# Rebalancing of the expert-tile phase: per-expert scaling, bias placement and the residual add moved between the vector, scalar and GpSimd engines

A Trainium2 kernel in raw Bass, reviewed for correctness before it was run.

## The reference

~~~python
import numpy as np
import jax
import jax.numpy as jnp
def _softmax(x, axis=-1):
    return jax.nn.softmax(x, axis=axis)
def _gelu(x):
    return jax.nn.gelu(x, approximate=True)
def _silu(x):
    return jax.nn.silu(x)
def _sigmoid(x):
    return jax.nn.sigmoid(x)
def _layernorm(x, axis=-1, eps=1e-05):
    m = jnp.mean(x, axis=axis, keepdims=True)
    v = jnp.var(x, axis=axis, keepdims=True)
    return (x - m) / jnp.sqrt(v + eps)
def _scatter_add(tgt, idx, src, axis=0):
    return tgt.at[idx].add(src)
def _segment_sum(src, seg, n):
    return jax.ops.segment_sum(src, seg, n)
kernel_name = 'mk_adj_ffn_d1_adj_r2_4bbfe2'
def setup_inputs(seed: int=0):
    np.random.seed(seed)
    _w = jnp.asarray
    def _rec_inputs():
        import jax
        import jax.numpy as jnp
        _gk = jax.random.key(seed)
        x = -0.0002928 + 1 * jax.random.normal(jax.random.fold_in(_gk, 1), (16, 512, 128), jnp.float32)
        _w = (1.0 + jnp.arange(512, dtype=jnp.float32)) ** (-0.5)
        _w = _w / _w.mean()
        _pij = jnp.clip(0.015625 * _w[:, None] * _w[None, :], 0.0, 1.0)
        _a = jax.random.uniform(jax.random.fold_in(_gk, 2), (16, 512, 512)) < _pij
        _a = jnp.logical_or(_a, jnp.swapaxes(_a, -1, -2))
        _a = jnp.logical_or(_a, jnp.eye(512, dtype=bool))
        _af = _a.astype(jnp.float32)
        _af = _af * jax.random.uniform(jax.random.fold_in(_gk, 3), (16, 512, 512), jnp.float32, 0.05, 1)
        adj = _af
        return (x, adj)
    x, adj = _rec_inputs()
    def _L0_gnn_setup():
        import jax, jax.numpy as jnp
        import numpy as np
        LN_EPS = 1e-05
        key = jax.random.key(seed)
        k1, k2, k3, k4 = jax.random.split(key, 4)
        B, N, F, O = (8, 1024, 128, 128)
        x = jax.random.normal(k1, (B, N, F), dtype=jnp.float32)
        adj = jax.random.uniform(k2, (B, N, N), dtype=jnp.float32)
        gamma = jnp.ones((F,), jnp.float32)
        beta = jnp.zeros((F,), jnp.float32)
        W_self = jax.random.normal(k3, (F, O), dtype=jnp.float32) * (1.0 / np.sqrt(F))
        W_neigh = jax.random.normal(k4, (F, O), dtype=jnp.float32) * (1.0 / np.sqrt(F))
        return {'x': x, 'adj': adj, 'gamma': gamma, 'beta': beta, 'W_self': W_self, 'W_neigh': W_neigh}
    _L0_gnn_all = _L0_gnn_setup()
    _L0_gnn_in = {k: v for k, v in _L0_gnn_all.items() if k in ('gamma', 'beta', 'W_self', 'W_neigh')}
    del _L0_gnn_all
    def _L0_ffn_setup():
        import jax, jax.numpy as jnp
        import numpy as np
        D_MODEL = 128
        EXPERT_DIM = 256
        NUM_EXPERTS = 8
        TOP_K = 2
        SEQ_LEN = 1024
        BATCH = 2
        key = jax.random.key(seed)
        ks = jax.random.split(key, 8)
        s = 0.02
        x = jax.random.normal(ks[0], (SEQ_LEN, BATCH, D_MODEL), dtype=jnp.float32)
        Wg = jax.random.normal(ks[1], (D_MODEL, NUM_EXPERTS), dtype=jnp.float32) * s
        bg = jax.random.normal(ks[2], (NUM_EXPERTS,), dtype=jnp.float32) * s
        bias = jnp.zeros((NUM_EXPERTS,), dtype=jnp.float32)
        W1 = jax.random.normal(ks[3], (NUM_EXPERTS, D_MODEL, EXPERT_DIM), dtype=jnp.float32) * s
        b1 = jax.random.normal(ks[4], (NUM_EXPERTS, EXPERT_DIM), dtype=jnp.float32) * s
        W2 = jax.random.normal(ks[5], (NUM_EXPERTS, EXPERT_DIM, D_MODEL), dtype=jnp.float32) * s
        b2 = jax.random.normal(ks[6], (NUM_EXPERTS, D_MODEL), dtype=jnp.float32) * s
        return {'x': x, 'Wg': Wg, 'bg': bg, 'bias': bias, 'W1': W1, 'b1': b1, 'W2': W2, 'b2': b2}
    _L0_ffn_all = _L0_ffn_setup()
    _L0_ffn_in = {k: v for k, v in _L0_ffn_all.items() if k in ('Wg', 'bg', 'bias', 'W1', 'b1', 'W2', 'b2')}
    del _L0_ffn_all
    return {'x': x, 'adj': adj, 'L0_gnn_gamma': _L0_gnn_in['gamma'], 'L0_gnn_beta': _L0_gnn_in['beta'], 'L0_gnn_W_self': _L0_gnn_in['W_self'], 'L0_gnn_W_neigh': _L0_gnn_in['W_neigh'], 'L0_ffn_Wg': _L0_ffn_in['Wg'], 'L0_ffn_bg': _L0_ffn_in['bg'], 'L0_ffn_bias': _L0_ffn_in['bias'], 'L0_ffn_W1': _L0_ffn_in['W1'], 'L0_ffn_b1': _L0_ffn_in['b1'], 'L0_ffn_W2': _L0_ffn_in['W2'], 'L0_ffn_b2': _L0_ffn_in['b2']}
def reference(x, adj, L0_gnn_gamma, L0_gnn_beta, L0_gnn_W_self, L0_gnn_W_neigh, L0_ffn_Wg, L0_ffn_bg, L0_ffn_bias, L0_ffn_W1, L0_ffn_b1, L0_ffn_W2, L0_ffn_b2):
    import jax
    import jax.numpy as jnp
    def _L0_gnn_ref(x, adj, gamma, beta, W_self, W_neigh):
        import jax, jax.numpy as jnp
        import numpy as np
        LN_EPS = 1e-05
        mu = jnp.mean(x, axis=-1, keepdims=True)
        var = jnp.mean(jnp.square(x - mu), axis=-1, keepdims=True)
        xn = (x - mu) * jax.lax.rsqrt(var + LN_EPS) * gamma + beta
        d_out = jnp.sum(adj, axis=1)
        d_in = jnp.sum(adj, axis=2)
        s_out = jnp.where(d_out != 0, jax.lax.rsqrt(d_out), 0.0)
        s_in = jnp.where(d_in != 0, jax.lax.rsqrt(d_in), 0.0)
        A_norm = s_out[:, :, None] * adj * s_in[:, None, :]
        eye = jnp.eye(adj.shape[1], dtype=adj.dtype)
        L = eye[None, :, :] - A_norm
        neighbor = jnp.einsum('bij,bjf->bif', L, xn)
        pre = xn @ W_self + neighbor @ W_neigh
        return jax.nn.softplus(pre)
    def _L0_ffn_ref(x, Wg, bg, bias, W1, b1, W2, b2):
        import jax, jax.numpy as jnp
        import numpy as np
        D_MODEL = 128
        EXPERT_DIM = 256
        NUM_EXPERTS = 8
        TOP_K = 2
        SEQ_LEN = 1024
        BATCH = 2
        x_flat = x.reshape(-1, D_MODEL)
        gate_logits = x_flat @ Wg + bg + bias
        topk_vals, topk_idx = jax.lax.top_k(gate_logits, TOP_K)
        topk_w = jax.nn.softmax(topk_vals, axis=-1)
        combine = (jax.nn.one_hot(topk_idx, NUM_EXPERTS, dtype=x.dtype) * topk_w[..., None]).sum(axis=1)
        h = jax.nn.relu(jnp.einsum('td,edh->teh', x_flat, W1) + b1)
        y = jnp.einsum('teh,ehd->ted', h, W2) + b2
        out = jnp.einsum('ted,te->td', y, combine)
        return out.reshape(x.shape)
    x = x + _L0_gnn_ref(_layernorm(x, axis=-1), adj, L0_gnn_gamma, L0_gnn_beta, L0_gnn_W_self, L0_gnn_W_neigh)
    x = x + _L0_ffn_ref(_layernorm(x, axis=-1), L0_ffn_Wg, L0_ffn_bg, L0_ffn_bias, L0_ffn_W1, L0_ffn_b1, L0_ffn_W2, L0_ffn_b2)
    return x
_drawn_inputs = setup_inputs
def setup_inputs(seed=0):
    import zlib
    import numpy as np
    out = dict(_drawn_inputs(seed))
    spreads = {'L0_gnn_gamma': (1.0, 0.2), 'L0_gnn_beta': (0.0, 0.1), 'L0_ffn_bias': (0.0, 0.426)}
    factors = {'L0_ffn_bg': 8.0, 'L0_ffn_W1': 2.902, 'L0_ffn_b1': 28.597, 'L0_ffn_b2': 5.932}
    for name, (base, spread) in spreads.items():
        noise = np.random.default_rng([zlib.crc32(name.encode()), seed]).standard_normal(out[name].shape)
        drawn = base * np.exp(spread * noise) if base else spread * noise
        out[name] = jnp.asarray(drawn.astype(out[name].dtype))
    for name, factor in factors.items():
        out[name] = (out[name] * factor).astype(out[name].dtype)
    return out
~~~

## The kernel before

This version passed the check below.

Parts that the change does not touch are left out, as marked.

~~~python
from contextlib import ExitStack
import concourse.bass as bass
from concourse import mybir
F32 = mybir.dt.float32
BF16 = mybir.dt.bfloat16
F16 = mybir.dt.float16
I32 = mybir.dt.int32
ALU = mybir.AluOpType
ACT = mybir.ActivationFunctionType
AX_X = mybir.AxisListType.X
RMAX = bass.bass_isa.ReduceOp.max
P = 128
EPS = 1e-5
def gnn_moe_kernel(nc, x, adj, gamma, beta, w_self, w_neigh, w_gate, b_gate, bias_gate, w1, b1, w2, b2, out):
    B, N, D = x.shape
    E, _, H = w1.shape
    T = N // P
    HC = H // P
    TOKENS = B * N
    PAIRS = [(a, b) for a in range(E) for b in range(a + 1, E)]
    NPAIR = len(PAIRS)
    REGION = TOKENS + P
    DUMMY = NPAIR * REGION
    FULL = TOKENS // P
    TILES = FULL + NPAIR
    ROW = D + 8
    SHIFT, RSTD, WA, TOKEN = D, D + 1, D + 2, D + 4
    SKIPPED = 1 << 20
    TURNS = B // 2
    assert N == T * P == 512 and D == P and E == 8 and B % 2 == 0 and HC == 2
    sorted_rows = nc.dram_tensor("sorted_rows", (DUMMY + P, ROW), F32, kind="Internal").ap()
    b1_parts = nc.dram_tensor("b1_parts", (3, E * H), BF16, kind="Internal").ap()
    b2_parts = nc.dram_tensor("b2_parts", (3, E * D), BF16, kind="Internal").ap()
# ... lines 34 to 36 left out
    with ExitStack() as ctx:
        def sb(name, shape, dt=F32):
            return ctx.enter_context(nc.sbuf_tensor(name, shape, dt))
        def pair_of(name, shape, dt=F32):
            return [sb(f"{name}{i}", shape, dt) for i in range(2)]
        def bank(name):
            return ctx.enter_context(nc.psum_tensor(name, [P, 512], F32))
        def sem(name):
            return ctx.enter_context(nc.semaphore(name))
# ... lines 46 to 166 left out
        yb = pair_of("yb", [P, D])
        yo = [sb(f"yo{i}", [P, D]) for i in range(4)]
        bank_a = [bank("bank_a0"), bank("bank_a1")]
        bank_x = bank("bank_x")
# ... lines 171 to 176 left out
        rank_p = bank_r[:, 0:T * NPAIR]
        bank_t, bank_h, bank_y = [bank_x, bank_z], bank_a, [bank_p, bank_g]
        consts_in, weights_in = sem("consts_in"), sem("weights_in")
        adj_in, x_in, xr_in = sem2("adj_in"), sem2("x_in"), sem2("xr_in")
        scattered = sem2("scattered")
        bias_out, bias_placed = sem("bias_out"), sem("bias_placed")
        pads_out = sem("pads_out")
        tile_loaded = [sem(f"tile_loaded{i}") for i in range(4)]
        stored = [sem(f"stored{i}") for i in range(4)]
        pool_c, dve_c, act_c, peak_ready = sem("pool_c"), sem("dve_c"), sem("act_c"), sem("peak_ready")
        var_ready, y_ready = sem("var_ready"), sem("y_ready")
        u_ready, ug_ready, xn_ready = sem("u_ready"), sem("ug_ready"), sem("xn_ready")
        xn_t_made, xn_t_ready = sem("xn_t_made"), sem("xn_t_ready")
        adj_t_made, adj_t_ready = sem("adj_t_made"), sem("adj_t_ready")
        deg_ready, degy_ready, sxn_ready = sem("deg_ready"), sem("degy_ready"), sem("sxn_ready")
        z_made, z_ready, p_made, p_ready = sem("z_made"), sem("z_ready"), sem("p_made"), sem("p_ready")
        g_made, pre_ready, lg_ready, sp_ready = sem("g_made"), sem("pre_ready"), sem("lg_ready"), sem("sp_ready")
        x1_ready, var2_ready, y2_ready, x2_ready = sem("x1_ready"), sem("var2_ready"), sem("y2_ready"), sem("x2_ready")
        x2_t_made, x2_t_ready = sem("x2_t_made"), sem("x2_t_ready")
        logits_made, logits_read, gap_ready, e_ready = sem("logits_made"), sem("logits_read"), sem("gap_ready"), sem("e_ready")
        row_ready, pick_ready, rank_made, slot_ready = sem("row_ready"), sem("pick_ready"), sem("rank_made"), sem("slot_ready")
        pay_ready, sdeg_ready, norm2_ready, dve9 = sem("pay_ready"), sem("sdeg_ready"), sem("norm2_ready"), sem("dve9")
        degc_ready, w_ready, counted = sem("degc_ready"), sem("w_ready"), sem("counted")
        dve1, dve2, dve3, dve4, dve5, dve6, dve7, dve8 = (sem(f"dve{i}") for i in range(1, 9))
        act1, act2, act3, act4 = (sem(f"act{i}") for i in range(1, 5))
        pool2, pool3 = sem("pool2"), sem("pool3")
        count_made, tab_steps, tab_ready, tab_t, tab_row = (
            sem("count_made"), sem("tab_steps"), sem("tab_ready"), sem("tab_t"), sem("tab_row"))
        w_placed, b_placed = sem("w_placed"), sem("b_placed")
        tn_ready, t_made, th_ready, tl_ready = sem("tn_ready"), sem("t_made"), sem("th_ready"), sem("tl_ready")
        h_made, hh_ready, hl_ready = sem("h_made"), sem("hh_ready"), sem("hl_ready")
        y_made, sum_ready, yb_ready, yo_ready = sem("y_made"), sem("sum_ready"), sem("yb_ready"), sem("yo_ready")
        class Item:
            def __init__(self, n, par, turn, slot):
                self.n, self.par, self.turn, self.slot = n, par, turn, slot
        def item(n, unroll=2):
            return Item(n, n % 2, n // unroll, n % unroll)
        def pipeline(eng, count, stages, step, unroll=2, between=None, begin=None):
            def at(i):
                return item(i, unroll) if 0 <= i < count else None
            peeled = -(-(stages - 1 + unroll) // unroll) * unroll
            for i in range(peeled):
                if begin and i % unroll == 0:
                    begin(i)
                step(*[at(i - j) for j in range(stages)])
                if between:
                    between(i)
            with eng.Fori(peeled // unroll, count // unroll) as turn:
                if begin:
                    begin(turn * unroll)
                for i in range(unroll):
                    step(*[Item(turn * unroll + (i - j), (i - j) % 2, turn + (i - j) // unroll, (i - j) % unroll)
                           for j in range(stages)])
            for i in range(count, count + stages - 1):
                if begin and i % unroll == 0:
                    begin(i)
                step(*[at(i - j) for j in range(stages)])
        def after(eng, signal, value):
            if not isinstance(value, int) or value > 0:
                eng.wait_ge(signal, value)
        def apart(eng, met, signal, value):
            if not isinstance(value, int):
                value = eng.to_reg(value)
            eng.wait_ge(*met)
            eng.wait_ge(signal, value)
        class Steps:
            def __init__(self, eng, own, n, per):
                self.eng, self.own, self.base, self.per, self.n = eng, own, n * per, per, 0
            def then(self, ins, met=None):
                self.n += 1
                assert self.n <= self.per
                ins.then_inc(self.own, 1)
                value = self.base + self.n
                yield
# ... lines 251 to 266 left out
        U = 4
        POOL_BLANK, POOL_ALL = 6, 19
        DVE_GATE, DVE_PEAK, DVE_BIAS, DVE_ALL = 2, 4, 4 + 12, 4 + 12 + 2
        ACT_W = 2
        PLACE = 2
        def expert_numbers(eng, i):
            first, count = i - PLACE, U
            if isinstance(i, int):
# ... lines 275 to 282 left out
        def _(sp_e):
# ... lines 284 to 289 left out
            def load_again(g):
                after(sp_e, x1_ready, g.n - 1)
                sp_e.dma_start(xr_s[g.par][:], x_v[g.n]).then_inc(xr_in[g.par], 16)
            def load(g0, g1):
                if g0:
                    load_graph(g0)
                if g1:
                    load_again(g1)
            def load_rest(i):
# ... lines 299 to 304 left out
                if i == 1:
                    b1_v = b1.rearrange("e h -> (e h)").rearrange("(p c) -> p c", p=P)
                    b2_v = b2.rearrange("e d -> (e d)").rearrange("(p c) -> p c", p=P)
                    for dst, src in ((w1f[:], w1.rearrange("e d h -> d e h")),
                                     (w2f[:], w2.rearrange("e (c h) d -> h e c d", h=P)),
                                     (bv[:, 0:NB1], b1_v), (bv[:, NB1:NB1 + NB2], b2_v)):
                        sp_e.dma_start(dst, src).then_inc(weights_in, 16)
                    sp_e.wait_ge(pool_c, POOL_BLANK)
                    sp_e.dma_start(sorted_rows[DUMMY:DUMMY + P, :], blank_rows[:]).then_inc(pads_out, 16)
            pipeline(sp_e, B, 2, load, between=load_rest)
            sp_e.wait_ge(pool_c, POOL_ALL)
            sp_e.wait_ge(dve_c, DVE_BIAS)
            sp_e.dma_start(b1_parts.rearrange("s (p c) -> p s c", p=P), bpart[:, :, 0:NB1]).then_inc(bias_out, 16)
            sp_e.dma_start(b2_parts.rearrange("s (p c) -> p s c", p=P), bpart[:, :, NB1:NB1 + NB2]).then_inc(bias_out, 16)
            sp_e.wait_ge(bias_out, 16 * 2)
            sp_e.dma_start(b_all[0:3, :, 0:H], b1_parts.rearrange("s (e h) -> s e h", e=E)).then_inc(bias_placed, 16)
            sp_e.dma_start(b_all[0:3, :, H:H + D], b2_parts.rearrange("s (e h) -> s e h", e=E)).then_inc(bias_placed, 16)
            sp_e.wait_ge(tab_ready, 2)
            for par in range(2):
                sp_e.wait_ge(scattered[par], 16 * T * TURNS)
            sp_e.wait_ge(pads_out, 16)
            def load_tile(g):
                row = sp_e.value_load(table[0:1, bass.ds(g.n, 1), 0], min_val=0, max_val=DUMMY)
                after(sp_e, tile_loaded[g.slot], 16 * g.turn)
                sp_e.wait_ge(tab_ready, 2)
                sp_e.dma_start(rows_in[:, bass.ds(g.n, 1), :].rearrange("p a d -> p (a d)"),
                               sorted_rows[bass.ds(row, P), :]).then_inc(tile_loaded[g.slot], 16)
            def pad(q):
                row = sp_e.value_load(pad_row[0:1, bass.ds(q, 1)], min_val=0, max_val=DUMMY)
                sp_e.dma_start(sorted_rows[bass.ds(row, P), :], blank_rows[:]).then_inc(pads_out, 16)
            for i in range(U):
                load_tile(item(i, U))
# ... lines 337 to 345 left out
            for i in range(U):
                sp_e.wait_ge(stored[i], 16 * (TILES // U))
        @block.gpsimd
        def _(pool):
            count = [0]
            def made(ins, wait=False):
                count[0] += 1
                ins.then_inc(pool_c, 1)
                if wait:
                    pool.wait_ge(pool_c, count[0])
            made(pool.memset(ident[:], 0.0), True)
            made(pool.affine_select(out=ident[:], in_=ident[:], compare_op=ALU.not_equal, fill=1.0, base=0,
# ... lines 358 to 363 left out
            def constants():
                made(pool.memset(step4[:], 2 * N))
                for par in range(2):
                    made(pool.memset(pay[par][:], 0.0))
                    made(pool.iota(tid[par][:], [[P, T]], base=par * N, channel_multiplier=1,
                                   allow_small_or_imprecise_dtypes=True))
                pool.wait_ge(pool_c, count[0])
                pool.memset(ones_pair[:], 1.0)
                pool.memset(zero_i[:], 0)
# ... lines 373 to 395 left out
            def affine(g):
# ... lines 397 to 402 left out
                pool.tensor_tensor(xn_s[g.par][:], xn_s[g.par][:], per_tile(beta_b[:], D),
                                   ALU.add).then_inc(xn_ready, 1)
            def residual(g):
                pool.wait_ge(sp_ready, g.n + 1)
                pool.wait_ge(xr_in[g.par], 16 * (g.turn + 1))
                after(pool, scattered[g.par], 16 * T * g.turn)
                pool.tensor_tensor(pay[g.par][:, :, 0:D], sp[g.par][:], xr_s[g.par][:], ALU.add).then_inc(x1_ready, 1)
                s = Steps(pool, pool2, g.n, 2)
                yield from s.then(pool.tensor_tensor(pay[g.par][:, :, TOKEN].bitcast(I32), tid[g.par][:], zero4[:], ALU.add))
                yield from s.then(pool.tensor_tensor(tid[g.par][:], tid[g.par][:], step4[:], ALU.add))
                s.close()
            def weights(g):
# ... lines 415 to 419 left out
                yield from s.then(pool.tensor_tensor(w[:, 5, :], w[:, 3, :], w[:, 4, :], ALU.mult))
                yield from s.then(pool.tensor_tensor(pay[g.par][:, :, WA], w[:, 2, :], w[:, 5, :], ALU.add))
                pool.tensor_tensor(pay[g.par][:, :, WA + 1], w[:, 1, :], w[:, 5, :],
                                   ALU.subtract).then_inc(pay_ready, 1)
                s.close()
            def scatter(g):
                n = g.n + 1 if isinstance(g.n, int) else pool.to_reg(g.n + 1)
                pool.wait_ge(pool_c, POOL_ALL)
                pool.wait_ge(pay_ready, n)
                pool.wait_ge(slot_ready, n)
                for t in range(T):
                    pool.indirect_dma_start(
                        sorted_rows[:, :], bass.IndirectOffsetOnAxis(ap=slot[g.par][:, t:t + 1], axis=0),
                        pay[g.par][:, t, :], None).then_inc(scattered[g.par], 16)
            def graphs(g0, g1, g2, g3):
                if g0:
                    affine(g0)
                if g3:
                    weave(weights(g3))
                    scatter(g3)
                if g1:
                    weave(residual(g1))
            def between(i):
                if i == 1:
                    pool.wait_ge(dve_c, DVE_PEAK)
                    pool.partition_all_reduce(peak_all[:], peak2[:], P, RMAX).then_inc(peak_ready, 1)
            constants()
            pool.wait_ge(consts_in, 16 * 7)
            pipeline(pool, B, 4, graphs, between=between)
            def rows_of(g):
                return rows_in[:, bass.ds(g.n, 1), :].rearrange("p a d -> p (a d)")
            def sum_experts(g):
                after(pool, stored[g.slot], 16 * g.turn)
                pool.wait_ge(pool_c, POOL_ALL)
                pool.wait_ge(yb_ready, g.n + 1)
                pool.tensor_tensor(yo[g.slot][:], ya[g.par][:], yb[g.par][:], ALU.add).then_inc(sum_ready, 1)
                pool.tensor_tensor(token[g.slot][:], rows_of(g)[:, TOKEN:TOKEN + 1].bitcast(I32), zero_i[:], ALU.add)
            def add_residual(g):
                apart(pool, (pool_c, POOL_ALL), sum_ready, g.n + 1)
                pool.tensor_tensor(yo[g.slot][:], yo[g.slot][:], rows_of(g)[:, 0:D], ALU.add).then_inc(yo_ready, 1)
            def store_rows(g):
                apart(pool, (pool_c, POOL_ALL), yo_ready, g.n + 1)
                pool.indirect_dma_start(
                    out_rows, bass.IndirectOffsetOnAxis(ap=token[g.slot][:], axis=0),
                    yo[g.slot][:], None, bounds_check=TOKENS - 1, oob_is_err=False).then_inc(stored[g.slot], 16)
            def tiles(g0, g1, g2):
                if g0:
                    sum_experts(g0)
                if g2:
                    store_rows(g2)
                if g1:
                    add_residual(g1)
            pipeline(pool, TILES, 3, tiles, unroll=U)
        @block.scalar
        def _(act):
            act.preload_act_table_set("natural_log_exp_and_others")
            def root(dst, src, n):
                act.activation(dst[1], src, ACT.Ln).then_inc(n[0], 1)
                act.wait_ge(n[0], n[1])
                return act.activation(dst[0], dst[1], ACT.Exp, scale=-0.5)
            def first_guess(g):
                act.wait_ge(var_ready, g.n + 1)
                r = rs[g.par]
                root((r[:, 1, :], r[:, 2, :]), r[:, 0, :], (act1, g.n + 1)).then_inc(y_ready, 1)
            def sum_rows(g):
                act.wait_ge(adj_in[g.par], 16 * (g.turn + 1))
                after(act, sdeg_ready, g.n - 1)
                for t in range(T):
                    last = act.activation(junk[:, t, :], adj_s[g.par][:, t, :], ACT.Copy,
                                          accum_out=deg[g.par][:, 0, t:t + 1])
                last.then_inc(deg_ready, 1)
            def evacuate(g, t):
                act.wait_ge(adj_t_made, T * g.n + t + 1)
                if t == 0:
                    after(act, z_made, g.n - 1)
                act.activation(adj_t[g.par][:, t, :], bank_a[t % 2][:], ACT.Copy,
                               accum_out=deg[g.par][:, 1, t:t + 1]).then_inc(adj_t_ready, 1)
            def degree_guess(g):
# ... lines 498 to 500 left out
            def xn_out(g):
                act.wait_ge(xn_t_made, g.n + 1)
                after(act, p_made, g.n - 1)
                act.activation(xn_t[g.par][:], bank_x[:], ACT.Copy).then_inc(xn_t_ready, 1)
            def scale_xn(g):
                act.wait_ge(sdeg_ready, g.n + 1)
                act.wait_ge(xn_ready, g.n + 1)
                after(act, z_made, g.n - 1)
                for t in range(T):
                    last = act.activation(sxn[g.par][:, t, :], xn_s[g.par][:, t, :], ACT.Copy,
                                          scale=s_deg[g.par][:, 0, t:t + 1])
                last.then_inc(sxn_ready, 1)
            def p_out(g):
                act.wait_ge(p_made, g.n + 1)
                after(act, pre_ready, g.n - 1)
                act.activation(p_s[g.par][:], bank_p[:], ACT.Copy).then_inc(p_ready, 1)
            def softplus(g):
                act.wait_ge(pre_ready, g.n + 1)
# ... lines 519 to 533 left out
            def x2_out(g):
                act.wait_ge(x2_t_made, g.n + 1)
                act.activation(x2_t[g.par][:], bank_x[:], ACT.Copy).then_inc(x2_t_ready, 1)
            def gate_exp(g):
                act.wait_ge(gap_ready, g.n + 1)
                after(act, pay_ready, g.n - 1)
                act.activation(e4[g.par][:], m4[g.par][:, 4, :], ACT.Exp).then_inc(e_ready, 1)
            def graphs(g0, g1, g2, g3, g4):
                if g1:
                    evacuate(g1, 3)
# ... lines 544 to 551 left out
                if g3:
                    second_guess(g3)
                if g0:
                    evacuate(g0, 0)
                    first_guess(g0)
                if g1:
                    xn_out(g1)
                if g3:
                    second_normalise(g3)
                if g0:
                    evacuate(g0, 1)
                if g3:
                    x2_out(g3)
                if g2:
                    softplus(g2)
                if g1:
                    scale_xn(g1)
                if g0:
                    evacuate(g0, 2)
            def between(i):
                if i == 3:
                    act.wait_ge(weights_in, 16 * 4)
                    act.wait_ge(dve_c, DVE_BIAS)
                    act.activation(w_all[:, :, 0, :], w1f[:], ACT.Copy,
                                   scale=scale_f[:, 0:1]).then_inc(act_c, 1)
                    act.activation(w_all[:, :, 2, :], w2f[:].rearrange("p e c d -> p e (c d)"), ACT.Copy,
                                   scale=scale_f[:, 1:2]).then_inc(act_c, 1)
            pipeline(act, B, 5, graphs, between=between)
            def normal_row(g):
                act.wait_ge(dve_c, DVE_ALL)
                act.wait_ge(tile_loaded[g.slot], 16 * (g.turn + 1))
                after(act, t_made, g.n - 1)
                row = rows_in[:, bass.ds(g.n, 1), :].rearrange("p a d -> p (a d)")
                act.activation(tn[g.par][:], row[:, 0:D], ACT.Identity, bias=row[:, SHIFT:SHIFT + 1],
                               scale=row[:, RSTD:RSTD + 1]).then_inc(tn_ready, 1)
            def lead_x(g):
                act.wait_ge(t_made, g.n + 1)
                act.activation(th[g.par][:], bank_t[g.par][:, 0:P], ACT.Copy).then_inc(th_ready, 1)
            def lead_h(g):
                act.wait_ge(h_made, g.n + 1)
                after(act, y_made, g.n - 1)
                act.activation(hh[g.par][:], bank_h[g.par][:], ACT.Relu).then_inc(hh_ready, 1)
            def scale_both(g):
                act.wait_ge(dve_c, DVE_ALL)
                act.wait_ge(y_made, g.n + 1)
                after(act, sum_ready, g.n - 1)
                row = rows_in[:, bass.ds(g.n, 1), :].rearrange("p a d -> p (a d)")
                act.activation(ya[g.par][:], bank_y[g.par][:, 0:D], ACT.Copy, scale=row[:, WA:WA + 1])
                act.activation(yb[g.par][:], bank_y[g.par][:, D:2 * D], ACT.Copy,
                               scale=row[:, WA + 1:WA + 2]).then_inc(yb_ready, 1)
            def tiles(g0, g1, g2, g3, g4, g5, g6):
                if g4:
                    lead_h(g4)
                if g2:
                    lead_x(g2)
                if g0:
                    normal_row(g0)
                if g6:
                    scale_both(g6)
            act.wait_ge(tab_ready, 2)
            pipeline(act, TILES, 7, tiles, unroll=U)
        @block.vector
        def _(dve):
            count = [0]
            def made(ins, wait=True):
                count[0] += 1
                ins.then_inc(dve_c, 1)
                if wait:
                    dve.wait_ge(dve_c, count[0])
            def newton(s, r, arg, y, t1, t2, dst):
                yield from s.then(dve.scalar_tensor_tensor(out=t1, in0=y, scalar=-0.5, in1=arg, op0=ALU.mult, op1=ALU.mult))
                yield from s.then(dve.tensor_tensor(t2, t1, y, ALU.mult))
                yield from s.then(dve.scalar_tensor_tensor(out=dst, in0=t2, scalar=1.5, in1=y, op0=ALU.add, op1=ALU.mult))
            def statistics(g):
                dve.wait_ge(x_in[g.par], 16 * (g.turn + 1))
                s = Steps(dve, dve1, g.n, 2)
                for t in range(T):
                    last = dve.bn_stats(st[g.par][:, t, :], x_s[g.par][:, t, :])
                    if t < T - 1:
                        yield
                yield from s.then(last, met=(pool_c, 1))
                for t in range(T):
                    last = dve.bn_aggr(mv[g.par][:, t, :], st[g.par][:, t, :])
                yield from s.then(last)
                s.close()
                dve.tensor_scalar(rs[g.par][:, 0, :], mv[g.par][:, :, 1], 1.0 + EPS, EPS * EPS,
                                  ALU.mult, ALU.add).then_inc(var_ready, 1)
            def normalise(g):
                dve.wait_ge(y_ready, g.n + 1)
# ... lines 641 to 686 left out
            def second_norm(g):
# ... lines 688 to 697 left out
                s.close()
                dve.tensor_scalar(rs2[g.par][:, 0, :], mv2[g.par][:, :, 1], EPS, None, ALU.add).then_inc(var2_ready, 1)
            def second_root(g):
                r = rs2[g.par]
# ... lines 702 to 739 left out
            def place(g):
# ... lines 741 to 746 left out
                s.close()
                dve.tensor_copy(slot[i][:], slot_f[i][:]).then_inc(slot_ready, 1)
            def graphs(g0, g1, g2, g3, g4):
                weave(g3 and second_norm(g3), g0 and statistics(g0))
                if g2:
# ... lines 752 to 802 left out
            def group(*instructions):
                for ins in instructions:
                    ins.then_inc(tab_steps, 1)
                tab[0] += len(instructions)
                dve.wait_ge(tab_steps, tab[0])
            group(dve.tensor_scalar(base_all[:], pair_base_all[:], float(P), None, ALU.mult),
                  dve.tensor_scalar(rest_no[:], tile_no[:], -float(FULL), float(REGION // P), ALU.add, ALU.mult),
                  dve.tensor_scalar(tile_row[:, 0:1], tile_no[:], float(P), None, ALU.mult))
            group(dve.tensor_scalar(rest_of[:], pair_base_all[:], rest_no[:], None, ALU.is_equal))
# ... lines 812 to 815 left out
            group(dve.tensor_copy(n_full[:], cnt_i[:, 1, :]))
            group(dve.tensor_tensor_scan(ends[:], ones_pair[:], n_full[:], 0.0, ALU.mult, ALU.add),
                  dve.scalar_tensor_tensor(out=rest_row[:], in0=n_full[:], scalar=float(P), in1=base_all[:],
                                           op0=ALU.mult, op1=ALU.add))
            group(dve.tensor_tensor(starts[:], ends[:], n_full[:], ALU.subtract),
                  dve.tensor_scalar(inside[:, 1, :], ends[:], tile_no[:], None, ALU.is_gt),
                  dve.tensor_tensor(prod[:, 1, :], rest_of[:], rest_row[:], ALU.mult))
            group(dve.tensor_scalar(inside[:, 0, :], starts[:], tile_no[:], None, ALU.is_le),
                  dve.scalar_tensor_tensor(out=row_of[:], in0=starts[:], scalar=-float(P), in1=base_all[:],
                                           op0=ALU.mult, op1=ALU.add))
            group(dve.tensor_tensor(inside[:, 2, :], inside[:, 0, :], inside[:, 1, :], ALU.mult))
            group(dve.tensor_tensor(inside[:, 3, :], inside[:, 2, :], rest_of[:], ALU.add),
                  dve.tensor_tensor(prod[:, 0, :], inside[:, 2, :], row_of[:], ALU.mult),
                  dve.tensor_copy(prod[:, 4, :], inside[:, 2, :]))
            group(dve.tensor_tensor(prod[:, 2, :], inside[:, 3, :], pair_a[:], ALU.mult),
                  dve.tensor_tensor(prod[:, 3, :], inside[:, 3, :], pair_b[:], ALU.mult),
                  dve.tensor_reduce(any_pair[:], inside[:, 3, :], AX_X, ALU.add))
            group(dve.tensor_reduce(vals[:], prod[:], AX_X, ALU.add),
                  dve.tensor_scalar(tile_row[:, 2:3], any_pair[:], -float(DUMMY), float(DUMMY), ALU.mult, ALU.add))
            group(dve.tensor_tensor(tile_row[:, 1:2], tile_row[:, 0:1], vals[:, 4:5], ALU.mult))
            group(dve.scalar_tensor_tensor(out=tile_row[:, 3:4], in0=tile_row[:, 1:2], scalar=vals[:, 0:1],
                                           in1=tile_row[:, 2:3], op0=ALU.add, op1=ALU.add))
            group(dve.tensor_tensor(vals[:, 1:2], tile_row[:, 3:4], vals[:, 1:2], ALU.add))
            dve.tensor_copy(tab_cols[:], vals[:, 1:4]).then_inc(tab_ready, 1)
            dve.wait_ge(tab_t, 1)
            dve.tensor_copy(table[:].rearrange("p n c -> p c n"), bank_z[0:1, 0:3 * P].rearrange("p (c n) -> p c n", c=3)).then_inc(tab_ready, 1)
            experts = {}
            def load_experts(n):
                experts.update(expert_numbers(dve, n))
            def place_weights(g):
                after(dve, y_made, g.n - (U - 1))
                for k, e in enumerate(experts[g.slot]):
                    dve.tensor_copy(w_two[g.slot][:, k].rearrange("p i h -> p (i h)"),
                                    w_all[:, bass.ds(e, 1), :, :].rearrange("p e i h -> p (e i h)"))
                    ins = dve.tensor_copy(b_two[g.slot][:, k], b_all[:, bass.ds(e, 1), :].rearrange("p e h -> p (e h)"))
                ins.then_inc(w_placed, 1)
            def rest_x(g):
                dve.wait_ge(th_ready, g.n + 1)
                dve.tensor_tensor(tl[g.par][:], bank_t[g.par][:, 0:P], th[g.par][:], ALU.subtract).then_inc(tl_ready, 1)
            def rest_h(g):
                dve.wait_ge(hh_ready, g.n + 1)
                dve.scalar_tensor_tensor(out=hl[g.par][:], in0=bank_h[g.par][:], scalar=0.0, in1=hh[g.par][:],
                                         op0=ALU.max, op1=ALU.subtract).then_inc(hl_ready, 1)
            def tiles(g0, g1, g2, g3, g4):
                if g2:
                    place_weights(g2)
                if g4:
                    rest_h(g4)
                if g2:
                    rest_x(g2)
            dve.wait_ge(tab_ready, 2)
            dve.wait_ge(bias_placed, 16 * 2)
            pipeline(dve, TILES, 5, tiles, unroll=U, begin=load_experts)
        @block.tensor
        def _(pe):
            pe.wait_ge(pool_c, POOL_BLANK)
            def turn_adj(g, t):
                if t == 0:
                    pe.wait_ge(adj_in[g.par], 16 * (g.turn + 1))
                after(pe, adj_t_ready, T * g.n + t - 1)
                for r in range(T):
                    last = pe.transpose(bank_a[t % 2][:, r * P:(r + 1) * P], adj_s[g.par][:, r, t * P:(t + 1) * P], ident[:])
                last.then_inc(adj_t_made, 1)
            def turn_xn(g):
                pe.wait_ge(xn_ready, g.n + 1)
                after(pe, xn_t_ready, g.n)
                after(pe, x2_t_ready, g.n - 2)
                for t in range(T):
                    last = pe.transpose(bank_x[:, t * P:(t + 1) * P], xn_s[g.par][:, t, :], ident[:])
                last.then_inc(xn_t_made, 1)
            def product(g):
# ... lines 887 to 933 left out
            def count_rest(g):
# ... lines 935 to 942 left out
                mm.then_inc(counted, 1)
            def graphs(g0, g1, g2, g3, g4, g5):
                if g4:
                    turn_x2(g4)
                    gate(g4)
                if g2:
                    own_part(g2)
                if g5:
                    count_rest(g5)
                if g1:
                    turn_adj(g1, 3)
                if g2:
                    product(g2)
                if g4:
                    count_before(g4)
                if g0:
                    turn_adj(g0, 0)
                if g1:
                    turn_xn(g1)
                if g2:
                    neighbour_part(g2)
# ... lines 964 to 966 left out
            def between(i):
                if i == 1:
                    pe.wait_ge(dve_c, DVE_GATE)
                    pe.wait_ge(pool_c, POOL_ALL)
                    pe.matmul(rank_p, p_row[:], pair_base[:].rearrange("p t q -> p (t q)"), start=True, stop=False,
                              skip_group_check=True)
            pipeline(pe, B, 6, graphs, between=between)
            pe.matmul(pair_cols(0, 1), zero_bf[:], pick[0][:, 0, :], start=False, stop=True,
                      skip_group_check=True).then_inc(count_made, 1)
            pe.wait_ge(tab_ready, 1)
            for c in range(3):
                mm = pe.matmul(bank_z[0:1, c * P:(c + 1) * P], tab_cols[:, c:c + 1], ident[:], start=True, stop=True)
            mm.then_inc(tab_t, 1)
            pe.wait_ge(tab_ready, 2)
            def turn_rows(g):
                pe.wait_ge(tn_ready, g.n + 1)
                after(pe, tl_ready, g.n - 1)
                pe.transpose(bank_t[g.par][:, 0:P], tn[g.par][:], ident[:]).then_inc(t_made, 1)
            def first_layer(g):
                pe.wait_ge(tl_ready, g.n + 1)
                pe.wait_ge(w_placed, g.n + 1)
                after(pe, hl_ready, g.n - 1)
                for k in range(2):
                    for c in range(HC):
                        o = bank_h[g.par][:, (k * HC + c) * P:(k * HC + c + 1) * P]
                        lead, rest = (w_two[g.slot][:, k, i, c * P:(c + 1) * P] for i in (0, 1))
                        pe.matmul(o, b_two[g.slot][:, k, c * P:(c + 1) * P], ones_bf[:], start=True, stop=False)
                        pe.matmul(o, rest, th[g.par][:], start=False, stop=False)
                        pe.matmul(o, lead, tl[g.par][:], start=False, stop=False)
                        mm = pe.matmul(o, lead, th[g.par][:], start=False, stop=True)
                mm.then_inc(h_made, 1)
            def second_layer(g):
                pe.wait_ge(hl_ready, g.n + 1)
                after(pe, yb_ready, g.n - 1)
                for k in range(2):
                    o = bank_y[g.par][:, k * D:(k + 1) * D]
                    pe.matmul(o, ones_bf[:], b_two[g.slot][:, k, H:H + D], start=True, stop=False)
                    for c in range(HC):
                        w_lead, w_rest = (w_two[g.slot][:, k, i, c * D:(c + 1) * D] for i in (2, 3))
                        lead, rest = (v[g.par][:, (k * HC + c) * P:(k * HC + c + 1) * P] for v in (hh, hl))
                        pe.matmul(o, rest, w_lead, start=False, stop=False)
                        pe.matmul(o, lead, w_rest, start=False, stop=False)
                        mm = pe.matmul(o, lead, w_lead, start=False, stop=(c == HC - 1))
                mm.then_inc(y_made, 1)
            def tiles(g0, g1, g2, g3, g4, g5):
                if g1:
                    turn_rows(g1)
                if g3:
                    first_layer(g3)
                if g5:
                    second_layer(g5)
            pipeline(pe, TILES, 6, tiles, unroll=U)
_INS = ["x", "adj", "L0_gnn_gamma", "L0_gnn_beta", "L0_gnn_W_self", "L0_gnn_W_neigh", "L0_ffn_Wg", "L0_ffn_bg",
        "L0_ffn_bias", "L0_ffn_W1", "L0_ffn_b1", "L0_ffn_W2", "L0_ffn_b2"]
def kernel(**inputs):
# ... lines 1022 to 1027 left out
    for name in _INS:
        a = _np.ascontiguousarray(inputs[name])
        arrays[f"in_{name}_dram"] = a
        args.append(nc.dram_tensor(f"in_{name}_dram", a.shape, _mybir.dt.from_np(a.dtype), kind="ExternalInput").ap())
    shape = inputs["x"].shape
    args.append(nc.dram_tensor("out_dram", shape, _mybir.dt.float32, kind="ExternalOutput").ap())
# ... lines 1034 to 1037 left out
~~~

## The change

The tile phase is rebalanced so that no engine carries both expert outputs. The vector engine scales expert A's output and adds the residual in one `scalar_tensor_tensor`, while the scalar engine scales expert B's output and copies expert B's biases. GpSimd then has one add and the token copy per tile, so its pipeline shrinks from three stages to two. New signals `ya_ready` and `b_placed` carry the extra hand-offs.

~~~diff
--- before.py
+++ after.py
@@ -204,9 +204,9 @@
             sem("count_made"), sem("tab_steps"), sem("tab_ready"), sem("tab_t"), sem("tab_row"))
         w_placed, b_placed = sem("w_placed"), sem("b_placed")
         tn_ready, t_made, th_ready, tl_ready = sem("tn_ready"), sem("t_made"), sem("th_ready"), sem("tl_ready")
         h_made, hh_ready, hl_ready = sem("h_made"), sem("hh_ready"), sem("hl_ready")
-        y_made, sum_ready, yb_ready, yo_ready = sem("y_made"), sem("sum_ready"), sem("yb_ready"), sem("yo_ready")
+        y_made, ya_ready, sum_ready, yb_ready, yo_ready = sem("y_made"), sem("ya_ready"), sem("sum_ready"), sem("yb_ready"), sem("yo_ready")
         class Item:
             def __init__(self, n, par, turn, slot):
                 self.n, self.par, self.turn, self.slot = n, par, turn, slot
         def item(n, unroll=2):
@@ -450,27 +450,24 @@
                 return rows_in[:, bass.ds(g.n, 1), :].rearrange("p a d -> p (a d)")
             def sum_experts(g):
                 after(pool, stored[g.slot], 16 * g.turn)
                 pool.wait_ge(pool_c, POOL_ALL)
+                pool.wait_ge(ya_ready, g.n + 1)
                 pool.wait_ge(yb_ready, g.n + 1)
                 pool.tensor_tensor(yo[g.slot][:], ya[g.par][:], yb[g.par][:], ALU.add).then_inc(sum_ready, 1)
-                pool.tensor_tensor(token[g.slot][:], rows_of(g)[:, TOKEN:TOKEN + 1].bitcast(I32), zero_i[:], ALU.add)
-            def add_residual(g):
-                apart(pool, (pool_c, POOL_ALL), sum_ready, g.n + 1)
-                pool.tensor_tensor(yo[g.slot][:], yo[g.slot][:], rows_of(g)[:, 0:D], ALU.add).then_inc(yo_ready, 1)
+                pool.tensor_tensor(token[g.slot][:], rows_of(g)[:, TOKEN:TOKEN + 1].bitcast(I32), zero_i[:],
+                                   ALU.add).then_inc(yo_ready, 1)
             def store_rows(g):
                 apart(pool, (pool_c, POOL_ALL), yo_ready, g.n + 1)
                 pool.indirect_dma_start(
                     out_rows, bass.IndirectOffsetOnAxis(ap=token[g.slot][:], axis=0),
                     yo[g.slot][:], None, bounds_check=TOKENS - 1, oob_is_err=False).then_inc(stored[g.slot], 16)
-            def tiles(g0, g1, g2):
+            def tiles(g0, g1):
                 if g0:
                     sum_experts(g0)
-                if g2:
-                    store_rows(g2)
                 if g1:
-                    add_residual(g1)
-            pipeline(pool, TILES, 3, tiles, unroll=U)
+                    store_rows(g1)
+            pipeline(pool, TILES, 2, tiles, unroll=U)
         @block.scalar
         def _(act):
             act.preload_act_table_set("natural_log_exp_and_others")
             def root(dst, src, n):
@@ -590,14 +587,21 @@
             def lead_h(g):
                 act.wait_ge(h_made, g.n + 1)
                 after(act, y_made, g.n - 1)
                 act.activation(hh[g.par][:], bank_h[g.par][:], ACT.Relu).then_inc(hh_ready, 1)
-            def scale_both(g):
+            experts = {}
+            def load_experts(n):
+                experts.update(expert_numbers(act, n))
+            def place_biases(g):
+                act.wait_ge(dve_c, DVE_ALL)
+                after(act, y_made, g.n - (U - 1))
+                act.activation(b_two[g.slot][:, 1], b_all[:, bass.ds(experts[g.slot][1], 1), :].rearrange(
+                    "p e h -> p (e h)"), ACT.Copy).then_inc(b_placed, 1)
+            def second_expert(g):
                 act.wait_ge(dve_c, DVE_ALL)
                 act.wait_ge(y_made, g.n + 1)
                 after(act, sum_ready, g.n - 1)
                 row = rows_in[:, bass.ds(g.n, 1), :].rearrange("p a d -> p (a d)")
-                act.activation(ya[g.par][:], bank_y[g.par][:, 0:D], ACT.Copy, scale=row[:, WA:WA + 1])
                 act.activation(yb[g.par][:], bank_y[g.par][:, D:2 * D], ACT.Copy,
                                scale=row[:, WA + 1:WA + 2]).then_inc(yb_ready, 1)
             def tiles(g0, g1, g2, g3, g4, g5, g6):
                 if g4:
@@ -606,11 +610,15 @@
                     lead_x(g2)
                 if g0:
                     normal_row(g0)
                 if g6:
-                    scale_both(g6)
+                    second_expert(g6)
+                if g2:
+                    place_biases(g2)
             act.wait_ge(tab_ready, 2)
-            pipeline(act, TILES, 7, tiles, unroll=U)
+            act.wait_ge(tab_ready, 2)
+            act.wait_ge(bias_placed, 16 * 2)
+            pipeline(act, TILES, 7, tiles, unroll=U, begin=load_experts)
         @block.vector
         def _(dve):
             count = [0]
             def made(ins, wait=True):
@@ -846,27 +854,35 @@
                 after(dve, y_made, g.n - (U - 1))
                 for k, e in enumerate(experts[g.slot]):
                     dve.tensor_copy(w_two[g.slot][:, k].rearrange("p i h -> p (i h)"),
                                     w_all[:, bass.ds(e, 1), :, :].rearrange("p e i h -> p (e i h)"))
-                    ins = dve.tensor_copy(b_two[g.slot][:, k], b_all[:, bass.ds(e, 1), :].rearrange("p e h -> p (e h)"))
-                ins.then_inc(w_placed, 1)
+                dve.tensor_copy(b_two[g.slot][:, 0], b_all[:, bass.ds(experts[g.slot][0], 1), :].rearrange(
+                    "p e h -> p (e h)")).then_inc(w_placed, 1)
             def rest_x(g):
                 dve.wait_ge(th_ready, g.n + 1)
                 dve.tensor_tensor(tl[g.par][:], bank_t[g.par][:, 0:P], th[g.par][:], ALU.subtract).then_inc(tl_ready, 1)
             def rest_h(g):
                 dve.wait_ge(hh_ready, g.n + 1)
                 dve.scalar_tensor_tensor(out=hl[g.par][:], in0=bank_h[g.par][:], scalar=0.0, in1=hh[g.par][:],
                                          op0=ALU.max, op1=ALU.subtract).then_inc(hl_ready, 1)
-            def tiles(g0, g1, g2, g3, g4):
+            def first_expert(g):
+                dve.wait_ge(y_made, g.n + 1)
+                after(dve, sum_ready, g.n - 1)
+                row = rows_in[:, bass.ds(g.n, 1), :].rearrange("p a d -> p (a d)")
+                dve.scalar_tensor_tensor(out=ya[g.par][:], in0=bank_y[g.par][:, 0:D], scalar=row[:, WA:WA + 1],
+                                         in1=row[:, 0:D], op0=ALU.mult, op1=ALU.add).then_inc(ya_ready, 1)
+            def tiles(g0, g1, g2, g3, g4, g5, g6):
                 if g2:
                     place_weights(g2)
                 if g4:
                     rest_h(g4)
                 if g2:
                     rest_x(g2)
+                if g6:
+                    first_expert(g6)
             dve.wait_ge(tab_ready, 2)
             dve.wait_ge(bias_placed, 16 * 2)
-            pipeline(dve, TILES, 5, tiles, unroll=U, begin=load_experts)
+            pipeline(dve, TILES, 7, tiles, unroll=U, begin=load_experts)
         @block.tensor
         def _(pe):
             pe.wait_ge(pool_c, POOL_BLANK)
             def turn_adj(g, t):
@@ -984,8 +1000,9 @@
                 pe.transpose(bank_t[g.par][:, 0:P], tn[g.par][:], ident[:]).then_inc(t_made, 1)
             def first_layer(g):
                 pe.wait_ge(tl_ready, g.n + 1)
                 pe.wait_ge(w_placed, g.n + 1)
+                pe.wait_ge(b_placed, g.n + 1)
                 after(pe, hl_ready, g.n - 1)
                 for k in range(2):
                     for c in range(HC):
                         o = bank_h[g.par][:, (k * HC + c) * P:(k * HC + c + 1) * P]
@@ -996,8 +1013,9 @@
                         mm = pe.matmul(o, lead, th[g.par][:], start=False, stop=True)
                 mm.then_inc(h_made, 1)
             def second_layer(g):
                 pe.wait_ge(hl_ready, g.n + 1)
+                after(pe, ya_ready, g.n - 1)
                 after(pe, yb_ready, g.n - 1)
                 for k in range(2):
                     o = bank_y[g.par][:, k * D:(k + 1) * D]
                     pe.matmul(o, ones_bf[:], b_two[g.slot][:, k, H:H + D], start=True, stop=False)
~~~

## The check

The check is the build for the chip, then a run in the instruction-level simulator with its race detector on. The run must end, and the outputs must be finite and agree with the reference within bounds. The ways it can end:

A. it passes
B. a data race: two accesses to the same memory (SBUF, PSUM or DRAM) that nothing orders, a PSUM bank conflict among them
C. a semaphore race: a wait that different increments can meet, or an increment or clear that is not ordered with a wait and can change what the wait sees
D. deadlock or hang: instructions wait on each other for ever, whether the build finds the cycle, the simulator stops, or the run times out
E. NaN or inf turns up in an output or on the way
F. wrong values: finite, but they differ from the reference by more than the check allows
G. a read of memory that was never written or still holds another tile's data, or an access out of bounds
H. the build refuses the kernel: no space, an operand or instruction that the hardware rules do not allow, or a check of the builder such as low-precision accumulation
I. the chip stops the program with an error

## The review, before the run

**PSUM `bank_y` (highest risk).** `bank_y[g.par]` is one 2 KiB bank, `bank_p` or `bank_g`.
- The old `scale_both` read both halves on the scalar engine, so program order kept the reads apart.
- Now `first_expert` on the vector engine reads `bank_y[g.par][:, 0:D]`. Its waits are `dve.wait_ge(y_made, g.n + 1)` and `after(dve, sum_ready, g.n - 1)`.
- `second_expert` on the scalar engine reads `bank_y[g.par][:, D:2 * D]`. Its waits include `y_made >= n+1` and `sum_ready >= n-1`.
- For tile 6, both wait for `y_made >= 7` and `sum_ready >= 5`. Neither waits for `ya_ready` or `yb_ready` of the same tile, so one PE increment releases both.
- The columns are disjoint, but the bank and all four quadrants are the same. The Trainium skill's PSUM page says a scalar-engine read against a vector-engine read of one bank and quadrant collides, disjoint columns included.
- `bank_t` and `bank_h` are also read by both engines, but there the vector read waits for `th_ready` or `hh_ready`, which the scalar read raises. `bank_y` has no such link.

**Reuse of `bank_y`.** `second_layer(n)` waits for both `ya_ready` and `yb_ready` at n-1, so both reads of tile n-2 are finished. Safe.

**`ya`, `yb`.** There are two buffers each. Writers wait for `sum_ready >= n-1`, so tile n-2 has been summed. `sum_experts` waits for both producers at n+1. Safe.

**`yo`, `token`.** There are four slots, guarded by `stored[g.slot] >= 16 * g.turn`. `yo_ready` now rides on the token copy, after the `yo` add on the same engine. The old code relied on the same in-order completion for `token`. Safe.

**`b_two`.** The vector engine writes `[:, 0]` and the scalar engine writes `[:, 1]`, which are disjoint. Both wait for `y_made >= n-3`, so tile n-4 in that slot is finished. `first_layer` waits for `w_placed` and `b_placed`. Safe.

**`b_all`, `table`.** The scalar engine waits for `bias_placed >= 32` and `tab_ready >= 2` before its pipeline. The doubled `tab_ready` wait is harmless.

**`rows_in` on the vector engine.** There is no direct `tile_loaded` wait. The chain is `tile_loaded` → `tn_ready` → `t_made`, then PE program order to `y_made`. Every tile has its own columns. Ordered.

**Counts and liveness.** TILES is 64 + 28 = 92, a multiple of 4. With seven stages 12 trips are peeled, with two stages 8. Each new signal rises once per tile from one engine. At trip i, `place_biases(i-2)` and `second_expert(i-6)` both need `y_made >= i-5`. That comes from PE trip i-1, which needs scalar and vector trip i-2. There is no cycle.

**Tail of the pipelines.** With seven stages the tail covers 92 to 97, so `begin` fires at 92 and also at 96. `expert_numbers(…, 96)` starts at tile 94, past the last one. The integer branch appears to clip this, but its body is not shown, which leaves a small build risk.

**Operands and numerics.** `first_expert` has one PSUM input and a fp32 `[P,1]` scalar. It computes `y_a*w_a + x`, and GpSimd adds `y_b*w_b`, the same sum in another order. The bias copy is from bf16 parts and should be exact. A run-time offset on a vector scalar pointer is not seen elsewhere in the shown code, though scalar-engine scale and bias pointers already use one.

The place that deserves the least trust is the pair `first_expert` and `second_expert` on `bank_y[g.par]`. It passes only if the detector ignores two reads of one bank.

A 0.31, B 0.54, C 0.03, D 0.03, E 0.01, F 0.02, G 0.01, H 0.04, I 0.01

Forecast: B.

## The result

The version failed with a data race.

~~~text
PsumBankConflict: PSUM bank conflict (core 0): DVE READ(bank_p) and the earlier Activation READ(bank_p) both use PSUM bank 4, partitions 0-31, and nothing orders them: the earlier instruction is Activation instruction #470 and engine DVE is only synchronized with Activation instructions through #468. Two engines may not access one 2048-byte PSUM bank within the same 32-partition quadrant at the same time, reads included and whether or not their bytes overlap (here partitions 0-127 on Activation and 0-127 on DVE): the bank is one single-ported RAM per partition and the hardware does not arbitrate. On trn2 the NEFF runs to completion and NRT reports TRAINIUM_NC_ERROR_TYPE_PSUM_COLLISION (NRT_EXEC_COMPLETED_WITH_ERR, code 1004), a colliding read can return corrupted data and a colliding Activation or DVE write is mostly dropped; measured for every pairing of a PE write, an Activation read or write and a DVE read or write in one block, clean across quadrants and across banks. Order the two with a semaphore wait, or put them on different banks. (neuron-cc's scheduler fences such pairs, in a pass concourse does not run; Tile serializes the accesses to each PSUM bank.)
Prior Instruction I-1766 : ACT Activation wait:S[y_made]>=1 out=[dt.float32@yb0_set:[[128, 128], [1, 128]]] in=[dt.float32@bank_p_set+128:[[512, 128], [1, 128]], 0, dt.float32@rows_in_set+131:[[12512, 128], [1, 1]], 0] func=ActivationFunctionType.Copy  update:S[yb_ready]++1
Current Instruction I-3576 : DVE TensorScalarPtr wait:S[y_made]>=1 out=[dt.float32@ya0_set:[[128, 128], [1, 128]]] in=[dt.float32@bank_p_set:[[512, 128], [1, 128]], dt.float32@rows_in_set+130:[[12512, 128], [1, 1]], dt.float32@rows_in_set:[[12512, 128], [1, 128]]] op0=AluOpType.mult reverse0=False op1=AluOpType.add reverse1=False apply_transpose=False is_tensor_scalar_addr=False is_scalar_tensor_tensor=True is_tensor_tensor_scan=False negate_second_output=False  update:S[ya_ready]++1
~~~

## The repair

A later version passed the same check. Against the failing version:

~~~diff
--- before.py
+++ after.py
@@ -446,19 +446,18 @@
             constants()
             pool.wait_ge(consts_in, 16 * 7)
             pipeline(pool, B, 4, graphs, between=between)
             def rows_of(g):
                 return rows_in[:, bass.ds(g.n, 1), :].rearrange("p a d -> p (a d)")
             def sum_experts(g):
                 after(pool, stored[g.slot], 16 * g.turn)
                 pool.wait_ge(pool_c, POOL_ALL)
                 pool.wait_ge(ya_ready, g.n + 1)
-                pool.wait_ge(yb_ready, g.n + 1)
                 pool.tensor_tensor(yo[g.slot][:], ya[g.par][:], yb[g.par][:], ALU.add).then_inc(sum_ready, 1)
                 pool.tensor_tensor(token[g.slot][:], rows_of(g)[:, TOKEN:TOKEN + 1].bitcast(I32), zero_i[:],
                                    ALU.add).then_inc(yo_ready, 1)
             def store_rows(g):
                 apart(pool, (pool_c, POOL_ALL), yo_ready, g.n + 1)
                 pool.indirect_dma_start(
                     out_rows, bass.IndirectOffsetOnAxis(ap=token[g.slot][:], axis=0),
                     yo[g.slot][:], None, bounds_check=TOKENS - 1, oob_is_err=False).then_inc(stored[g.slot], 16)
             def tiles(g0, g1):
@@ -598,26 +597,26 @@
                     "p e h -> p (e h)"), ACT.Copy).then_inc(b_placed, 1)
             def second_expert(g):
                 act.wait_ge(dve_c, DVE_ALL)
                 act.wait_ge(y_made, g.n + 1)
                 after(act, sum_ready, g.n - 1)
                 row = rows_in[:, bass.ds(g.n, 1), :].rearrange("p a d -> p (a d)")
                 act.activation(yb[g.par][:], bank_y[g.par][:, D:2 * D], ACT.Copy,
                                scale=row[:, WA + 1:WA + 2]).then_inc(yb_ready, 1)
             def tiles(g0, g1, g2, g3, g4, g5, g6):
+                if g6:
+                    second_expert(g6)
                 if g4:
                     lead_h(g4)
                 if g2:
                     lead_x(g2)
                 if g0:
                     normal_row(g0)
-                if g6:
-                    second_expert(g6)
                 if g2:
                     place_biases(g2)
             act.wait_ge(tab_ready, 2)
             act.wait_ge(tab_ready, 2)
             act.wait_ge(bias_placed, 16 * 2)
             pipeline(act, TILES, 7, tiles, unroll=U, begin=load_experts)
         @block.vector
         def _(dve):
             count = [0]
@@ -859,19 +858,19 @@
                     "p e h -> p (e h)")).then_inc(w_placed, 1)
             def rest_x(g):
                 dve.wait_ge(th_ready, g.n + 1)
                 dve.tensor_tensor(tl[g.par][:], bank_t[g.par][:, 0:P], th[g.par][:], ALU.subtract).then_inc(tl_ready, 1)
             def rest_h(g):
                 dve.wait_ge(hh_ready, g.n + 1)
                 dve.scalar_tensor_tensor(out=hl[g.par][:], in0=bank_h[g.par][:], scalar=0.0, in1=hh[g.par][:],
                                          op0=ALU.max, op1=ALU.subtract).then_inc(hl_ready, 1)
             def first_expert(g):
-                dve.wait_ge(y_made, g.n + 1)
+                dve.wait_ge(yb_ready, g.n + 1)
                 after(dve, sum_ready, g.n - 1)
                 row = rows_in[:, bass.ds(g.n, 1), :].rearrange("p a d -> p (a d)")
                 dve.scalar_tensor_tensor(out=ya[g.par][:], in0=bank_y[g.par][:, 0:D], scalar=row[:, WA:WA + 1],
                                          in1=row[:, 0:D], op0=ALU.mult, op1=ALU.add).then_inc(ya_ready, 1)
             def tiles(g0, g1, g2, g3, g4, g5, g6):
                 if g2:
                     place_weights(g2)
                 if g4:
                     rest_h(g4)
@@ -1009,19 +1008,18 @@
                         lead, rest = (w_two[g.slot][:, k, i, c * P:(c + 1) * P] for i in (0, 1))
                         pe.matmul(o, b_two[g.slot][:, k, c * P:(c + 1) * P], ones_bf[:], start=True, stop=False)
                         pe.matmul(o, rest, th[g.par][:], start=False, stop=False)
                         pe.matmul(o, lead, tl[g.par][:], start=False, stop=False)
                         mm = pe.matmul(o, lead, th[g.par][:], start=False, stop=True)
                 mm.then_inc(h_made, 1)
             def second_layer(g):
                 pe.wait_ge(hl_ready, g.n + 1)
                 after(pe, ya_ready, g.n - 1)
-                after(pe, yb_ready, g.n - 1)
                 for k in range(2):
                     o = bank_y[g.par][:, k * D:(k + 1) * D]
                     pe.matmul(o, ones_bf[:], b_two[g.slot][:, k, H:H + D], start=True, stop=False)
                     for c in range(HC):
                         w_lead, w_rest = (w_two[g.slot][:, k, i, c * D:(c + 1) * D] for i in (2, 3))
                         lead, rest = (v[g.par][:, (k * HC + c) * P:(k * HC + c + 1) * P] for v in (hh, hl))
                         pe.matmul(o, rest, w_lead, start=False, stop=False)
                         pe.matmul(o, lead, w_rest, start=False, stop=False)
                         mm = pe.matmul(o, lead, w_lead, start=False, stop=(c == HC - 1))
~~~

## Which parts matter

Each of these was run through the same check:

- only the part of the repair at lines 455 to 455 (from `pool.wait_ge(yb_ready, g.n + 1)`) of the failing version: failed with a data race, as before
- only the part of the repair at lines 607 to 607 (from `if g4:`) of the failing version: failed with a data race ("RaceCondition: Single-core race (core 0) / WRITE(yb0) without proper synchronization with prior op WRITE(yb0) which is Activation instruction #467, but this WRITE is only synchronized with Activation instructions through #462. / Prior Instruction I-1757 : ACT Activation wait:S[y_made]>=1 out=[dt.float32@yb0_set:[[128, 128], [1, 128]]] in=[dt.float32@bank_p_set+128:[[512, 128], [1, 128]], 0, dt.float32@rows_in_set+131:[[12512, 128], [1, 1]], 0] func=ActivationFunctionType.Copy  update:S[yb_ready]++1")
- only the part of the repair at lines 613 to 614 (from `if g6:`) of the failing version: deadlocked ("DeadlockException: Deadlock detected! / simulate(): machine quiescent with 37 timeline(s) still parked — deadlock: /   core 0 I-1000: parked on DeviceAcquire { device: Engine { engine: Pool, component: WAIT_STAGE }, role: OTHER, parts: DeviceParts { mask: 65535, mode: 0 } }")
- only the part of the repair at lines 868 to 868 (from `dve.wait_ge(y_made, g.n + 1)`) of the failing version: passed the check
- only the part of the repair at lines 1018 to 1018 (from `after(pe, yb_ready, g.n - 1)`) of the failing version: failed with a data race, as before

## Why

**The fault.** `bank_y[g.par]` is one PSUM bank holding both experts' outputs for a tile. Before the change, the scalar engine read both halves in turn. After it, two engines read the bank:

- `second_expert` (scalar) reads columns `D:2 * D` after `act.wait_ge(y_made, g.n + 1)`.
- `first_expert` (vector) reads columns `0:D` after `dve.wait_ge(y_made, g.n + 1)`.

The other wait that they share, `sum_ready` at `g.n - 1`, reaches only as far as tile n-2. One increment of `y_made` therefore releases both reads, and neither waits for the other. The columns differ, but bank and quadrants are the same.

**How the message arises.** Both instructions wait for `y_made>=1`, so the tile is 0, on `bank_p`. Stage 6 meets tile 0 in trip 6. The scalar engine's trip 6 runs `lead_h` of tile 2, `lead_x` of tile 4, `normal_row` of tile 6, then `second_expert` of tile 0.

The vector engine's trip 6 reaches `first_expert` after `rest_x` of tile 4, which waits for `th_ready` from `lead_x` of tile 4. That is its latest knowledge of the scalar engine. With `second_expert` as #470, `normal_row` is #469 and `lead_x` is #468, which matches "only synchronized with Activation instructions through #468".

**What cures it.** In `first_expert`, `dve.wait_ge(yb_ready, g.n + 1)` replaces the wait on `y_made`. `yb_ready` is raised by the scalar read itself, so the vector read starts after it. The matmuls stay covered, because the scalar read waited for `y_made`. This line alone passed the check. It is a real ordering of the two reads, not a silencing.

**What has nothing to do with it.**

- Dropping `pool.wait_ge(yb_ready, g.n + 1)` or `after(pe, yb_ready, g.n - 1)` alone failed as before. With the cure in place these waits are redundant, since `ya_ready` for a tile then implies `yb_ready` for it. Without the cure they are still needed.
- The call of `second_expert` moved to the front of the scalar `tiles` is two parts of the repair, and neither works alone.
  - The added call alone makes each tile write `yb` twice. The prior write #467 is the added call ahead of `lead_h` in trip 6, and the tool reports a second unordered write of `yb0`.
  - The removed call alone leaves nothing to raise `yb_ready`. In code order, Pool's `sum_experts` waits for it, the scalar `second_expert` that would raise it is never called, and `second_layer` on PE waits for it too. Pool stops at tile 0 and PE at `second_layer` of tile 2, with the vector and scalar engines behind PE. What I-1000 is, the message does not say.

**Would the move alone, both parts together, suffice?** Not run. By count it orders most tiles, since `lead_x` or `lead_h`, which the vector engine waits for, would follow `second_expert`. TILES is 92, and in trips 96 and 97 stages 2 and 4 are empty. There `first_expert` of tiles 90 and 91 would have no such wait.

The evidence does not settle what the move does for speed.

## On a chip

It can do harm on trn2 when the two reads overlap. The Trainium skill's PSUM page reports scalar-engine and vector-engine reads of one bank and quadrant colliding, disjoint columns included: the run completes with status 1004 and the readers mostly get wrong data. Whether the reads overlap in a given run depends on timing, which nothing here shows.

## The review in hindsight

The forecast and the place were right. The deciding step was "Neither waits for `ya_ready` or `yb_ready` of the same tile, so one PE increment releases both", joined to the rule that the bank and quadrant count, not the columns. The comparison with `bank_t` and `bank_h`, where `th_ready` and `hh_ready` chain the two readers, pointed straight at the missing link and at the form of the cure.

There is one real gap. The claim that nothing orders the reads rested on the waits inside `first_expert` and `second_expert` only. Earlier waits in the same vector trip, such as `rest_x` on `th_ready`, also order it against the scalar engine. Listing both `tiles` bodies in call order would have shown that this wait reaches `lead_x`, two instructions before `second_expert`, and so closes nothing.

The 0.31 for a pass was tied to a detector that "ignores two reads of one bank", although the rule the review had just cited counts reads against reads.

## What to carry to other kernels

When work on one PSUM bank is split between the vector and scalar engines, look for a wait by one reader on the other reader's own signal; a shared wait on the producer orders neither. Disjoint columns and reads on both sides do not help, because the conflict is per bank and 32-partition quadrant. To judge whether earlier waits order the pair, list both engines' calls for one trip in order, and count the peeled and tail trips too. Where one reader waits for the other's signal of the same tile, its own signal implies that one, so a downstream wait on the earlier reader's signal is redundant where the same instruction also waits for the later reader's signal of that tile.
